# A change to a kernel

A Trainium2 kernel in raw Bass. Each change is traced through the code before it is run; then its result is given, and at the end why.

## The inputs

From the reference program:

~~~python
kernel_name = 'mk_metaformer_d2_conv_nhwc768_r2_d189d4'
~~~

The reference program's inputs, by name, type and shape:

~~~text
x: float32 [1, 32, 32, 384]
L0_conv_qkv_w: float32 [384, 1152]
L0_conv_qkv_b: float32 [1152]
L0_conv_proj_w: float32 [384, 384]
L0_conv_proj_b: float32 [384]
L0_conv_rel_pos_h: float32 [63, 32]
L0_conv_rel_pos_w: float32 [63, 32]
L0_ffn_Wr: float32 [384, 8]
L0_ffn_br: float32 [8]
L0_ffn_Wgu: float32 [8, 384, 768]
L0_ffn_bgu: float32 [8, 768]
L0_ffn_Wd: float32 [8, 384, 384]
L0_ffn_bd: float32 [8, 384]
L1_conv_w_qkv: float32 [640, 384]
L1_conv_w_out: float32 [384, 384]
L1_ffn_Wg_s: float32 [1, 384, 768]
L1_ffn_Wu_s: float32 [1, 384, 768]
L1_ffn_Wd_s: float32 [1, 768, 384]
L1_ffn_Wg_r: float32 [8, 384, 768]
L1_ffn_Wu_r: float32 [8, 384, 768]
L1_ffn_Wd_r: float32 [8, 768, 384]
L1_ffn_W_router: float32 [384, 8]
L1_ffn_expert_bias: float32 [8]
~~~

## The kernel

This version passes the check below. Parts that the changes do not touch are left out, as marked.

~~~python
from contextlib import ExitStack
import concourse.bass as bass
from concourse import mybir
F32 = mybir.dt.float32
F32R = mybir.dt.float32r
I32 = mybir.dt.int32
U32 = mybir.dt.uint32
ACT = mybir.ActivationFunctionType
ALU = mybir.AluOpType
AX = mybir.AxisListType
P = 128
GRID = 32
T = GRID * GRID
NT = T // P
C = 384
KC = C // P
D = 32
G = P // D
QK_SCALE = D ** -0.5
REL_SCALE = D ** 0.5
BANK = 512
HALF = T // BANK
WIN = 7
# ... lines 24 to 29 left out
class Steps:
    def __init__(self, eng, sem):
        self.eng, self.sem, self.n, self.off = eng, sem, 0, None
# ... lines 33 to 38 left out
    def enter(self, turn, per_turn):
        self.first, self.per = self.n, per_turn
        self.off = turn * per_turn
    def leave(self, turns):
        assert self.n - self.first == self.per
        self.off = None
        self.n = self.first + self.per * turns
class Moe:
    def __init__(self, layer, inner, slots):
        self.layer, self.I, self.slots = layer, inner, slots
# ... lines 49 to 51 left out
def build(nc, x, qkv_w, qk_b, v_b, proj_w, proj_b, rel_both, Wr0, br0, Wgu0, bgu0, Wd0, bd0,
          w_qkv1, w_out1, Wg_s, Wu_s, Wd_s, Wg_r, Wu_r, Wd_r, Wr1, br1, out):
    ctx = ExitStack()
    base = [nc.sbuf_base + (-nc.sbuf_base) % 64]
    top = [0]
    def sb(name, shape, dt=F32):
# ... lines 58 to 60 left out
        t = nc.alloc_sbuf_tensor_at(name, shape, dt, offset=base[0])
        base[0] += size + (-size) % 64
        top[0] = max(top[0], base[0])
        return t
    moes = [Moe(0, 384, 4), Moe(1, 768, 2)]
    with ctx:
        def sem(name):
            return ctx.enter_context(nc.semaphore(name))
        X = sb("X", [P, NT, C])
        lane = base[0]
        Xn = sb("Xn", [P, NT, C])
        expS = nc.alloc_sbuf_tensor_at("expS", [P, 4, 2 * BANK], F32, offset=lane)
        k_part0 = nc.alloc_sbuf_tensor_at("k_part0", [P, 2, 2, T], F32R, offset=lane)
        base[0] = lane + 4 * 4 * 2 * BANK
        XnT = sb("XnT", [P, KC, T])
        ident = sb("ident", [P, P])
        before = sb("before", [P, P])
        ones = sb("ones", [P, P])
# ... lines 79 to 85 left out
        mask_const = nc.alloc_sbuf_tensor_at("mask_const", [P, T], F32, offset=base[0])
# ... lines 87 to 111 left out
        shared_base = base[0]
# ... lines 113 to 115 left out
        relh_bd = sb("relh_bd", [P, REL, G])
        relw_bd = sb("relw_bd", [P, REL, G])
        rel_t = sb("rel_t", [P, 2, REL])
        rel_diff = nc.alloc_sbuf_tensor_at("rel_diff", [P, GRID, GRID, G], F32, offset=base[0])
        V = sb("V", [P, NT, C])
        sum_exp = sb("sum_exp", [P, BANK])
        weighted_exp = sb("weighted_exp", [P, BANK])
        nmax = sb("nmax", [P, KC, G * NT])
        nmax_part = sb("nmax_part", [P, 2, G, NT // HALF])
        attT = XnT
        arena = base[0]
        STACK = 4 * G * T
        def at(name, shape, offset, dt=F32):
            size = 4
            for n in shape[1:]:
                size *= n
            assert arena + offset + size <= nc.sbuf_usable_end, (name, arena + offset + size, nc.sbuf_usable_end)
            return nc.alloc_sbuf_tensor_at(name, shape, dt, offset=arena + offset)
        Q_HI, Q_LO, RH_HI, RH_LO, RW_HI, RW_LO = range(6)
        parts0 = at("parts0", [P, KC, 6, T], 0, F32R)
        PARTS = 4 * KC * 6 * T
        QA = [[at("QA00", [P, G, T], PARTS, F32R), at("QA01", [P, G, T], 0, F32R)]]
        KS = [[at("KS00", [P, G, T], PARTS + STACK, F32R), at("KS01", [P, G, T], STACK, F32R)]]
        QB = [[at("QB00", [P, G, T], PARTS + 2 * STACK, F32R), at("QB01", [P, G, T], 2 * STACK, F32R)]]
        zero_src = at("zero_src", [P, C], PARTS)
        q32 = at("q32", [P, KC, T], PARTS + 2 * STACK)
# ... lines 142 to 147 stand in the diff
        gated = [at("gated0", [P, 2, 768], 73728)]
        pre = at("pre", [P, 2, 768], 79872)
        hid = [at("hid0", [P, 2, 384], 86016)]
        hidT = [at("hidT0", [P, 2, 3, P], 89088)]
        ks1 = at("KS10", [P, G, T], 92160, F32R)
        KS.append([ks1, ks1])
        QA.append([at("QA10", [P, G, T], 108544, F32R), at("QA11", [P, G, T], STACK, F32R)])
        QB.append([at("QB10", [P, G, T], 0, F32R), at("QB11", [P, G, T], 2 * STACK, F32R)])
        q_part1 = at("q_part1", [P, KC, 2, T], 3 * STACK, F32R)
        k_part1 = at("k_part1", [P, 2, T], 73728, F32R)
        Wqkv.append(at("Wqkv1", [P, KC, C + 2 * P], 124928))
        Wproj.append(at("Wproj1", [P, KC, C], 128000))
        I1 = moes[1].I
        Wgu.append(at("Wgu1", [P, 2, KC, 2 * I1], 0))
        Wd.append(at("Wd1", [P, 2, I1 // P, C], 36864))
        shared_gu = at("shared_gu", [P, KC, 2 * I1], 55296)
        shared_d = at("shared_d", [P, I1 // P, C], 73728)
        gated.append(at("gated1", [P, 2, I1], 82944))
        hid.append(at("hid1", [P, 2, I1], 89088))
        hidT.append(at("hidT1", [P, 2, I1 // P, P], 95232))
        shared_hidT = at("shared_hidT", [P, I1 // P, T], 82944)
        shared_gate = at("shared_gate", [P, 2, BANK], 107520)
        xn_hi = at("xn_hi", [P, KC, T], 111616, F32R)
        slot_gu, slot_d = 4 * KC * 2 * I1, 4 * (I1 // P) * C
        gu_hi = at("gu_hi", [P, KC, 2 * I1], slot_gu, F32R)
        gu_lo = at("gu_lo", [P, KC, 2 * I1], 2 * (slot_gu + slot_d), F32R)
        assert 2 * 4 * T <= slot_d
        xn_lo = [at(f"xn_lo{kc}", [P, T], 2 * slot_gu + slot_d + 4 * T * kc, F32R) for kc in range(2)]
        xn_lo.append(at("xn_lo2", [P, T], 123904, F32R))
        base[0] = shared_base
# ... lines 178 to 181 left out
        assert base[0] <= arena, (base[0], arena)
        PS = ctx.enter_context(nc.psum_tensor("PS", [P, 8, BANK], F32))
# ... lines 184 to 216 left out
        parts_stored = sem("parts_stored")
# ... lines 218 to 222 left out
        v_biased = sem("v_biased")
        max_psum = sem("max_psum")
        max_done = sem("max_done")
        max_merged = sem("max_merged")
        nmax_psum = sem("nmax_psum")
        nmax_act = sem("nmax_act")
# ... lines 229 to 235 stand in the diff
        proj_dve = sem("proj_dve")
        xs_zeroed = sem("xs_zeroed")
        zero_ready = sem("zero_ready")
        logits_psum = sem("logits_psum")
        logits_act = sem("logits_act")
        route_psum = sem("route_psum")
# ... lines 242 to 279 left out
        PARTS_STORED = KC - 1
        K_DMAS = 2 * G
        def placed(dmas, layer, c):
            return 16 * sum(dmas[la][ch] for la in range(2) for ch in range(KC)
                            if (la, ch) <= (layer, c) and ch % 2 == c % 2)
        JOBS = [2 * KC * HALF + 16, (KC + 1) * HALF]
        def jobs(layer):
            if layer == 0:
                first = [("q", c, half) for half in range(HALF) for c in range(KC)]
                rel = [("relh", n, 0) for n in range(8)] + [("relw", n, 0) for n in range(8)]
                k = [("k", c, half) for c in range(KC) for half in range(HALF)]
                every = first + k[:HALF] + rel + k[HALF:]
# ... lines 292 to 297 left out
        LATE_JOBS = JOBS[0] - 2 * HALF
# ... lines 299 to 309 left out
        def units(layer):
            out = []
            for half in range(HALF):
                for kt in range(NT):
                    lo, hi = (0, NT - 1) if layer == 0 else (kt - 1, kt + 1)
                    lo, hi = max(lo, 4 * half), min(hi, 4 * half + 3)
                    if lo <= hi:
                        out.append((half, kt, (lo - 4 * half) * P, (hi + 1 - 4 * half) * P))
# ... lines 318 to 322 left out
            return parts0[:, :, RW_LO if lo else RW_HI, :].rearrange("p c (n r) -> p c r n", r=GRID)[:, :, 4 * a:4 * a + 4, :], src
        U = [len(units(0)), len(units(1))]
        PV_BEFORE = [0, KC * U[0]]
        TILES = G * NT // HALF
        BLOCKS = KC * HALF
        def pieces(hb):
            return TILES * HALF if 0 < hb < BLOCKS else TILES
# ... lines 330 to 335 stand in the diff
            return (0, T) if layer == 0 else (max(qt - 1, 0) * P, min(qt + 2, NT) * P)
# ... lines 337 to 342 stand in the diff
            if hb % BLOCKS == 0:
                return i, 0, T, 2 * (i % 3)
            if hb < BLOCKS:
                return i // HALF, i % HALF * BANK, (i % HALF + 1) * BANK, 4 + i % 2
            return i, 0, T, 4 + i % 2
        FIRST, TURNS = 2, (ROUTED_BLOCKS - 2 - 3) // 4
        LAST = FIRST + 4 * TURNS
# ... lines 350 to 364 left out
        def _(sp):
# ... lines 366 to 371 left out
            for g in range(G):
# ... lines 373 to 387 left out
            def place_heads(dst, rows, c, kind, done):
                order = "(g p) t -> p g t" if kind == "qk" else "(p g) t -> p g t"
                place(dst, rows.rearrange(order, g=G), done)
            def place_direct(dst, src, kind, done):
                for g in range(G):
                    rows = src[D * g:D * g + D] if kind == "qk" else src[g:P:G]
                    place(dst[:, g, :], rows.bitcast(F32), done)
            def place_same(dst, rows, done):
                place(dst, rows.rearrange("p (a t) -> p a t", a=1).broadcast_to([rows.shape[0], G, T]), done)
# ... lines 397 to 414 left out
            def store_parts(c):
                sp.dma_start(part_rows[c].rearrange("n p t -> p n t"), parts0[:, c].bitcast(F32)).then_inc(parts_stored, 16)
# ... lines 417 to 435 left out
            sp.dma_start(key_rows[0][0:1, :].rearrange("p (a n) -> p a n", n=P),
                         ones[D:D + 1, :].rearrange("p (a n) -> p a n", a=1).broadcast_to([1, T // P, P])).then_inc(const_stored, 16)
# ... lines 438 to 468 left out
            sp.wait_ge(parts_stored, 16 * PARTS_STORED)
# ... lines 470 to 474 left out
            sp.wait_ge(score_psum, 2 * U[0])
# ... lines 476 to 500 left out
            sp.wait_ge(score_psum, 2 * (PV_BEFORE[1] + U[1]))
# ... lines 502 to 511 left out
        def _(pool):
            st = Steps(pool, pool_step)
            st.wait(pool.memset(ident[:, :], 0.0))
            st.wait(pool.affine_select(out=ident[:, :], in_=ident[:, :], compare_op=ALU.not_equal, fill=1.0,
                                       base=0, pattern=[[-1, P]], channel_multiplier=1))
# ... lines 517 to 520 left out
            pool.wait_ge(rel_in, 16 * G)
            for g in range(G):
                rows = slice(D * g, D * g + D)
                st.wait(pool.tensor_scalar(relh_bd[rows, :, g], rel_t[rows, 0, :], REL_SCALE, None, ALU.mult))
                st.wait(pool.tensor_scalar(relw_bd[rows, :, g], rel_t[rows, 1, :], REL_SCALE, None, ALU.mult))
            window = bass.AP(relh_bd, 0, [[relh_bd[:, :, :].ap[0][0], P], [G, GRID], [G, GRID], [1, G]])
            first = relh_bd[:, 0:GRID, :].rearrange("p i (a g) -> p i a g", a=1).broadcast_to([P, GRID, GRID, G])
            st.wait(pool.tensor_tensor(rel_diff[:, :, :, :], window, first, ALU.subtract))
            pool.sem_inc(rel_ready, 1)
            st.wait(pool.memset(ones[:, :], 1.0))
            st.wait(pool.affine_select(out=before[:, :], in_=ones[:, :], compare_op=ALU.is_gt, fill=0.0,
                                       base=0, pattern=[[1, P]], channel_multiplier=-1))
            st.wait(pool.iota(iota_e[:, :], pattern=[[1, E]], base=0, channel_multiplier=0,
                              allow_small_or_imprecise_dtypes=True))
            st.wait(pool.iota(iota_blk[:, :], pattern=[[1, 32]], base=0, channel_multiplier=0,
                              allow_small_or_imprecise_dtypes=True))
            st.wait(pool.iota(thresholds[:, :], pattern=[[P, 8]], base=0, channel_multiplier=0,
# ... lines 538 to 542 left out
            st.wait(pool.affine_select(out=kc[D:2 * D], in_=kc[D:2 * D], compare_op=ALU.not_equal, fill=1.0,
                                       base=-(GRID - 1), pattern=[[1, GRID], [0, GRID]], channel_multiplier=1))
            st.wait(pool.affine_select(out=kc[2 * D:3 * D], in_=kc[2 * D:3 * D], compare_op=ALU.not_equal, fill=1.0,
                                       base=-(GRID - 1), pattern=[[0, GRID], [1, GRID]], channel_multiplier=1))
# ... lines 547 to 549 left out
            for lo, hi, start, slope in ((0, 3, 0, 0), (3, 28, 0, 1), (28, 32, 25, 0)):
                n = hi - lo
                for rows, by_row in ((slice(D, 2 * D), True), (slice(2 * D, 3 * D), False)):
                    view = mc[rows, lo:hi, :] if by_row else mc[rows, :, lo:hi]
                    pat = (lambda s: [[s, n], [0, GRID]]) if by_row else (lambda s: [[0, GRID], [s, n]])
                    st.wait(pool.affine_select(out=view, in_=view, compare_op=ALU.is_ge, fill=MASKED,
                                               base=GRID - 1 - start, pattern=pat(-slope), channel_multiplier=-1))
                    st.wait(pool.affine_select(out=view, in_=view, compare_op=ALU.is_ge, fill=MASKED,
                                               base=start + WIN - 1 - (GRID - 1), pattern=pat(slope),
                                               channel_multiplier=1))
            pool.sem_inc(pool_const, 1)
            for layer in range(2):
                if layer == 0:
                    pool.wait_ge(bias_in, 16 * 2)
                    pool.wait_ge(xn_ready, NT)
                    pool.tensor_tensor(X[:, :, :], X[:, :, :],
                                       p_bias[:, :].rearrange("p (a c) -> p a c", a=1).broadcast_to([P, NT, C]),
                                       ALU.add).then_inc(x_biased, 1)
                    for t in range(NT):
                        pool.wait_ge(v_copied, t + 1)
                        pool.tensor_tensor(V[:, t, :], V[:, t, :], v_bias[:, :], ALU.add).then_inc(v_biased, 1)
                if layer:
                    pool.wait_ge(job_dve, job_number(1, "k", 0))
# ... lines 573 to 588 stand in the diff
                        pool.dma_start(dst_gu[:, :, n * width:(n + 1) * width],
                                       src.rearrange("(k p) n -> p k n", p=P)).then_inc(done, 16)
                    pool.dma_start(dst_d, down.rearrange("(k p) n -> p k n", p=P)).then_inc(done, 16)
                def expert(e, slot):
                    one = lambda w: w[bass.ds(e, 1)].rearrange("a k n -> (a k) n")
                    gate_up, down = ([Wg_r, Wu_r], Wd_r) if layer else ([Wgu0], Wd0)
                    load_weights([one(w) for w in gate_up], one(down), Wgu[layer][:, slot], Wd[layer][:, slot], w_in)
# ... lines 596 to 618 left out
                for q in range(early, m.slots):
                    pool.wait_ge(w_in, W_BEFORE[layer] + q * W_LOAD[layer])
                    pool.wait_ge(shared_psum, HALF * m.IC)
# ... lines 622 to 638 left out
        def _(act):
            def ln_and_transposes(n):
                def root(half):
                    act.wait_ge(var_ready, 2 * n + half + 1)
                    tiles = slice(NT // 2 * half, NT // 2 * (half + 1))
                    act.activation(std[:, tiles], var_eps[:, tiles], ACT.Sqrt).then_inc(std_ready, 1)
                def copy(half, kc):
                    act.wait_ge(xT_psum, 6 * n + 3 * half + kc + 1)
                    act.activation(XnT[:, kc, half * BANK:(half + 1) * BANK], PS[:, 3 * half + kc, :],
                                   ACT.Copy).then_inc(xT_act, 1)
# ... lines 649 to 656 left out
            for layer in range(2):
# ... lines 658 to 660 left out
                for n, (kind, a, b) in enumerate(jobs(layer)):
                    act.wait_ge(job_psum, JOBS[0] * layer + n + 1)
                    bank = job_bank(layer, n)
                    cols = slice(b * BANK, (b + 1) * BANK)
                    if kind == "q":
# ... lines 666 to 669 left out
                        else:
                            act.activation(q_part(1, a, False)[:, cols], PS[:, bank, :], ACT.Copy).then_inc(hi_act, 1)
                        continue
                    if kind == "k":
# ... lines 674 to 678 left out
                        else:
                            act.activation(k_part(1, a, False)[:, cols], PS[:, bank, :], ACT.Copy).then_inc(hi_act, 1)
                        continue
                    dst, src = rel_views(kind, False, a, bank)
                    act.activation(dst, src, ACT.Copy).then_inc(hi_act, 1)
                base = PV_BEFORE[layer]
                def copy_rows(c, half, pair):
                    hb = BLOCKS * layer + HALF * c + half
                    if pair == 0:
                        act.wait_ge(nmax_psum, hb + 1)
                        act.wait_ge(b_in[c % 2], placed(B_DMAS, layer, c))
                    rows = 1 if layer == 0 else D
                    for g in (2 * pair, 2 * pair + 1):
# ... lines 692 to 713 stand in the diff
                if layer == 0:
                    act.wait_ge(k_stored, 16 * 2)
                per_half = U[layer] // HALF
                for c in range(KC):
                    for unit, (half, kt, lo, hi) in enumerate(units(layer)):
# ... lines 719 to 730 stand in the diff
                    act.wait_ge(shared_in, 16 * 3)
                    for f in chunks:
                        act.activation(chunk_of(gu_hi, f), chunk_of(shared_gu, f), ACT.Copy).then_inc(gu_hi_ready, 1)
                if layer:
                    round_weights(range(1))
                for half in range(HALF):
                    cols = slice(half * BANK, (half + 1) * BANK)
                    if layer:
                        if half:
                            act.wait_ge(xT_dve, 2 * (2 * layer + 2))
                        for kc in range(KC):
                            act.wait_ge(xT_act, 4 * (2 * layer + 1) + 3 + half)
                            act.activation(xn_hi[:, kc, cols], XnT[:, kc, cols], ACT.Copy).then_inc(xn_hi_ready, 1)
# ... lines 744 to 753 left out
                if layer:
                    for n in range(HALF * m.IC):
# ... lines 756 to 759 left out
                act.activation(warm[:, :], ones[:, 0:1], ACT.Silu if layer else ACT.Sigmoid)
                def copy_xT(b, par):
# ... lines 762 to 764 left out
                    act.activation(xbT[:, par].rearrange("p k n -> p (k n)"), PS[:, 6, 0:C], ACT.Copy).then_inc(bT_act, 1)
# ... lines 766 to 776 left out
                def copy_hT(b, par):
# ... lines 778 to 780 left out
                    act.activation(hidT[layer][:, par, 0:3].rearrange("p k n -> p (k n)"),
                                   PS[:, 3 * par, 0:3 * P], ACT.Copy).then_inc(hT_copied, 1)
# ... lines 783 to 794 left out
        def _(dve):
            st = Steps(dve, dve_step)
            def normalise(n, half, eps):
                tiles = range(NT // 2 * half, NT // 2 * (half + 1))
                ts = slice(tiles[0], tiles[-1] + 1)
                for t in tiles:
                    last = dve.bn_aggr(mv[:, t, :], stats[:, t, :])
                st.wait(last)
                dve.tensor_scalar(var_eps[:, ts], mv[:, ts, 1], eps, None, ALU.add).then_inc(var_ready, 1)
                dve.wait_ge(std_ready, 2 * n + half + 1)
                st.wait(dve.reciprocal(rstd[:, ts], std[:, ts]))
                for t in tiles:
                    dve.tensor_scalar(Xn[:, t, :], X[:, t, :], mv[:, t, 0:1], rstd[:, t:t + 1],
                                      ALU.subtract, ALU.mult).then_inc(xn_ready, 1)
            def copy_transposes(n):
                for kc in (1, 2):
                    dve.wait_ge(xT_psum, 6 * n + 3 + kc + 1)
                    dve.tensor_copy(XnT[:, kc, BANK:2 * BANK], PS[:, 3 + kc, :]).then_inc(xT_dve, 1)
# ... lines 813 to 817 left out
            for layer in range(2):
                if layer == 0:
                    for t in range(NT):
                        statistics(t, x_in[t // 2], 16)
                        if t % (NT // 2) == NT // 2 - 1:
                            normalise(0, t // (NT // 2), 1e-6)
# ... lines 824 to 826 left out
                for n, (kind, a, b) in enumerate(jobs(layer)):
                    bank = job_bank(layer, n)
                    cols = slice(b * BANK, (b + 1) * BANK)
                    dve.wait_ge(hi_act, JOBS[0] * layer + n + 1)
                    if kind in ("q", "k"):
# ... lines 832 to 834 left out
                        dve.scalar_tensor_tensor(part(layer, a, True)[:, cols], PS[:, bank, :], bias,
                                                 part(layer, a, False)[:, cols].bitcast(F32), ALU.add,
                                                 ALU.subtract).then_inc(job_dve, 1)
                    else:
                        dst, src = rel_views(kind, True, a, bank)
                        hi, _ = rel_views(kind, False, a, bank)
                        dve.tensor_tensor(dst, src, hi.bitcast(F32), ALU.subtract).then_inc(job_dve, 1)
                def maxima(hb, some):
                    for i in some:
                        j, k0, k1, bank = piece_place(hb, i)
                        c, g, qt = tile_of(hb, j)
                        lo, hi = keys_of(layer, qt)
# ... lines 847 to 849 left out
                        elif layer == 0:
                            src, dst = PS[:, bank, :], nmax_part[:, i % HALF, g, qt % (NT // HALF):qt % (NT // HALF) + 1]
                        else:
                            src, dst = PS[:, bank, 0:hi - lo], nmax[:, c, NT * g + qt:NT * g + qt + 1]
                        dve.tensor_reduce(dst, src, axis=AX.XY if hb == 0 else AX.X,
                                          op=ALU.max, negate=True).then_inc(max_done, 1)
                def merge(hb):
                    c, half = hb // HALF % KC, hb % HALF
                    dst = nmax[:, c, :].rearrange("p (g h n) -> p g h n", g=G, h=HALF)[:, :, half, :]
# ... lines 859 to 872 stand in the diff
                                merge(hb + 1)
                        if v == ROWS_AT[layer] and hb > first_block:
                            reciprocals(hb - 1, 1)
                reciprocals(end_block - 1, TAIL_CUTS)
                m = moes[layer]
                for t in range(NT):
# ... lines 879 to 881 left out
                    dve.tensor_tensor(X[:, t, :], X[:, t, :], PS[:, t, 0:C], ALU.add).then_inc(proj_dve, 1)
                    statistics(t, proj_dve, NT * layer + t + 1)
                    if t % (NT // 2) == NT // 2 - 1:
                        normalise(2 * layer + 1, t // (NT // 2), 1e-5)
                copy_transposes(2 * layer + 1)
                if layer:
                    for half in range(HALF):
                        cols = slice(half * BANK, (half + 1) * BANK)
# ... lines 890 to 909 left out
                dve.tensor_tensor(picked[:, :, :], chosen[:, 0], chosen[:, 1], ALU.add).then_inc(picked_ready, 1)
                dve.wait_ge(exp_gap, layer + 1)
                st.wait(dve.tensor_scalar(weight[:, 0, :], weight[:, 1, :], 1.0, None, ALU.add))
                st.wait(dve.reciprocal(weight[:, 0, :], weight[:, 0, :]))
                st.wait(dve.tensor_tensor(weight[:, 1, :], weight[:, 1, :], weight[:, 0, :], ALU.mult))
# ... lines 915 to 918 left out
                for r, shift in enumerate((1, 2, 4)):
                    src, dst = tile_cum[r], tile_cum[r + 1]
                    dve.tensor_copy(dst[:, 0:shift], src[:, 0:shift])
                    st.wait(dve.tensor_tensor(dst[:, shift:], src[:, shift:], src[:, :NT - shift], ALU.add))
                st.wait(dve.tensor_tensor(over[:, :, :], tile_cum[3][:, NT - 1, :].rearrange("p (e a) -> p e a", a=1).broadcast_to([P, E, 8]),
                                          thresholds[:, :].rearrange("p (a k) -> p a k", a=1).broadcast_to([P, E, 8]), ALU.is_gt))
                st.wait(dve.tensor_reduce(blk_cum[0][:, :], over[:, :, :], axis=AX.X, op=ALU.add))
                for r, shift in enumerate((1, 2, 4)):
                    src, dst = blk_cum[r], blk_cum[r + 1]
                    dve.tensor_copy(dst[:, 0:shift], src[:, 0:shift])
                    st.wait(dve.tensor_tensor(dst[:, shift:], src[:, shift:], src[:, :E - shift], ALU.add))
                st.wait(dve.tensor_tensor(start_row[:, :], blk_cum[3][:, :], blk_cum[0][:, :], ALU.subtract))
                st.wait(dve.tensor_scalar(start_row[:, :], start_row[:, :], float(P), None, ALU.mult))
                st.wait(dve.tensor_tensor(place[:, :, :], tile_cum[3][:, :, :], tile_cum[0][:, :, :], ALU.subtract))
                st.wait(dve.tensor_tensor(place[:, :, :], place[:, :, :], rank, ALU.add))
                st.wait(dve.tensor_tensor(place[:, :, :], place[:, :, :],
                                          start_row[:, :].rearrange("p (a e) -> p a e", a=1).broadcast_to([P, NT, E]), ALU.add))
                for k in range(TOP):
                    last = dve.tensor_tensor(place_k[:, k], place[:, :, :], chosen[:, k], ALU.mult)
                st.wait(last)
                st.wait(dve.tensor_reduce(row_f[:, :, :], place_k[:, :, :, :], axis=AX.X, op=ALU.add))
# ... lines 940 to 943 left out
                st.wait(dve.tensor_reduce(ord_f[:, 0:nr], blk_ge[:, 0:nr], axis=AX.X, op=ALU.add))
# ... lines 945 to 949 left out
                if layer:
                    for n in range(HALF * m.IC):
                        half, f = n // m.IC, n % m.IC
                        dve.wait_ge(shared_silu, n + 1)
                        dve.tensor_tensor(shared_hidT[:, f, half * BANK:(half + 1) * BANK], shared_gate[:, n % 2, :],
                                          PS[:, 2 * (n % 3) + 1, :], ALU.mult).then_inc(shared_hid, 1)
                    for t in range(NT):
                        dve.wait_ge(shared_y, t + 1)
                        dve.tensor_tensor(X[:, t, :], X[:, t, :], PS[:, 3 + t % 3, 0:C], ALU.add).then_inc(shared_added, 1)
# ... lines 959 to 964 left out
                def hidden(b, par):
                    I = m.I
                    if layer:
# ... lines 968 to 970 left out
                        dve.tensor_tensor(hid[layer][:, par, 0:I], gated[layer][:, par, 0:I], flat(3 * par, 3)[:, I:2 * I],
                                          ALU.mult).then_inc(hid_done, 1)
# ... lines 973 to 977 left out
                    st.wait(dve.tensor_tensor(pre[:, par, 0:2 * I], flat(3 * par, 2)[:, 0:2 * I],
                                              bgu[:, bass.ds(s, 1), :].rearrange("p a n -> p (a n)"), ALU.add))
# ... lines 980 to 984 left out
                    st.wait(dve.tensor_tensor(gated[layer][:, par, I:2 * I], gated[layer][:, par, 0:I], pre[:, par, 0:I], ALU.mult))
                    dve.scalar_tensor_tensor(hid[layer][:, par, 0:I], pre[:, par, I:2 * I], 1.0, gated[layer][:, par, I:2 * I],
                                             ALU.add, ALU.mult).then_inc(hid_done, 1)
                def stored_before(b, par):
                    return b * 8 + (layer * 16 * ((m.blocks + 1 - par) // 2) - 8 * par)
                def copy_y(b, par):
# ... lines 991 to 997 left out
                    else:
                        dve.tensor_tensor(yb[:, par, :], PS[:, 7, 0:C],
                                          bd[:, bass.ds(q % m.slots, 1), :].rearrange("p a n -> p (a n)"), ALU.add).then_inc(y_dve, 1)
# ... lines 1001 to 1021 left out
                for t in range(NT):
                    dve.wait_ge(got_in[t % 4], 64 * layer + 32 * (t // 4 + 1))
                    st.wait(dve.scalar_tensor_tensor(X[:, t, :], got[:, t % 4, 0, :], weight[:, 0, t:t + 1], X[:, t, :],
                                                     ALU.mult, ALU.add))
                    dve.scalar_tensor_tensor(X[:, t, :], got[:, t % 4, 1, :], weight[:, 1, t:t + 1], X[:, t, :],
                                             ALU.mult, ALU.add).then_inc(added, 1)
                    if layer == 0:
                        statistics(t, added, t + 1)
                        if t % (NT // 2) == NT // 2 - 1:
                            normalise(2, t // (NT // 2), 1e-6)
        @block.tensor
        def _(pe):
            pe.wait_ge(ident_ready, 1)
            def run_jobs(layer, first, end):
                pe.wait_ge(wq_in[layer], 16)
                for n, (kind, a, b) in list(enumerate(jobs(layer)))[first:end]:
# ... lines 1038 to 1040 left out
                    elif n >= 8:
                        evacuated(pe, layer, n - 8)
                    if kind in ("q", "k"):
# ... lines 1044 to 1046 left out
                        for kc in range(KC):
                            last = pe.matmul(PS[:, bank, :], Wqkv[layer][:, kc, col:col + P], XnT[:, kc, b * BANK:(b + 1) * BANK],
                                             start=kc == 0, stop=kc == KC - 1)
                    else:
                        if a == 0 and kind == "relh":
                            evacuated(pe, layer, HALF * KC - 1)
                            pe.wait_ge(rel_ready, 1)
                        for r in range(4):
# ... lines 1055 to 1058 left out
                            last = pe.matmul(PS[:, bank, r * KC * GRID:(r + 1) * KC * GRID].rearrange("p (c n) -> p c n", c=KC),
                                             table.rearrange("p j g -> p (j g)"), rhs, start=r == 0, stop=r == 3, skip_group_check=True)
                    last.then_inc(job_psum, 1)
            def transposes(n):
                layer = n // 2
                for half in range(HALF):
# ... lines 1065 to 1074 left out
                    if n % 2:
                        pe.wait_ge(const_in, 16 * 4)
                        pe.wait_ge(proj_dve, NT * layer + 7 + half)
                        for kc in range(KC):
                            last = pe.matmul(PS[0:E, 6 + half, :], router_w[:, layer, kc, :], XnT[:, kc, half * BANK:(half + 1) * BANK],
                                             start=kc == 0, stop=kc == KC - 1)
                        last.then_inc(logits_psum, 1)
                    elif half == 0:
                        run_jobs(layer, 0, EARLY_JOBS[layer])
            for layer in range(2):
# ... lines 1085 to 1099 left out
                def max_piece(hb, i):
                    j, k0, k1, bank = piece_place(hb, i)
                    c, g, qt = tile_of(hb, j)
                    number = max_before(hb) + i
                    lo, hi = keys_of(layer, qt)
                    lo, hi = max(lo, k0), min(hi, k1)
                    if hb % BLOCKS == 0:
                        if i >= 3:
                            pe.wait_ge(max_done, number - 2)
                    else:
                        if i == 0:
                            pe.wait_ge(nmax_act, 2 * hb)
                        pe.wait_ge(max_done, number if i == 0 else number - 1)
                    for k in range(lo, hi, BANK):
                        n = min(k + BANK, hi) - k
                        last = pe.matmul(PS[:, bank + (k - lo) // BANK, 0:n], QA[layer][c % 2][:, g, qt * P:(qt + 1) * P],
                                         KS[layer][c % 2][:, g, k:k + n], start=True, stop=True)
                    last.then_inc(max_psum, 1)
                def maxima_rows(hb):
                    if 0 < hb < BLOCKS:
# ... lines 1120 to 1122 left out
                    for n in range(NT // HALF):
                        for g in range(G):
                            c, column = hb // HALF % KC, NT * g + hb % HALF * (NT // HALF) + n
                            last = pe.matmul(PS[D * g:D * g + D, 4, n * P:(n + 1) * P],
                                             nmax[:, c, column:column + 1].broadcast_to([P, D]), ident[:, :],
                                             start=n == 0, stop=n == NT // HALF - 1, skip_group_check=True)
                    last.then_inc(nmax_psum, 1)
                def scores(c, u, pair):
                    half, kt, lo, hi = units(layer)[u]
                    use = 2 * (PV_BEFORE[layer] + U[layer] * c + u) + pair
                    if u % (U[layer] // 2) == 0:
                        pe.wait_ge(nmax_act, 2 * (BLOCKS * layer + HALF * c + half) + pair + 1)
                    if use >= 2:
                        pe.wait_ge(exp_done, use - 1)
                    for j in range(2):
                        g = 2 * pair + j
                        keys = KS[layer][c % 2][:, g, kt * P:(kt + 1) * P]
                        queries = slice(half * BANK + lo, half * BANK + hi)
                        pe.matmul(PS[:, 2 * pair + j, lo:hi], keys, QA[layer][c % 2][:, g, queries],
                                  start=True, stop=False)
# ... lines 1143 to 1168 stand in the diff
                for i in range(TILES):
                    max_piece(first_block, i)
                    if i % 2 == 1:
                        values(i // 2)
                maxima_rows(first_block)
                scores(0, 0, 0)
# ... lines 1175 to 1178 left out
                for c in range(KC):
                    for u in range(U[layer]):
                        half, v = u // (U[layer] // 2), u % (U[layer] // 2)
                        coming = first_block + HALF * c + half + 1
                        last_block = coming == first_block + BLOCKS
# ... lines 1184 to 1187 left out
                        after = (c, u + 1) if u + 1 < U[layer] else (c + 1, 0)
                        if after[0] < KC:
                            scores(*after, 0)
                        for i in some[:per]:
                            max_piece(coming, i)
                        if v == ROWS_AT[layer] and not last_block:
                            maxima_rows(coming)
                        if after[0] < KC:
                            scores(*after, 1)
# ... lines 1197 to 1205 stand in the diff
                        pe.wait_ge(wproj_in, 16 * (layer + 1))
                    for kc in range(KC):
                        last = pe.matmul(PS[:, t, 0:C], attT[:, kc, t * P:(t + 1) * P], Wproj[layer][:, kc, :],
                                         start=kc == 0, stop=kc == KC - 1)
                    last.then_inc(proj_psum, 1)
                m = moes[layer]
# ... lines 1212 to 1216 left out
                def ranks():
# ... lines 1218 to 1220 left out
                    pe.matmul(PS[:, 7, NT * E:2 * NT * E], ones[:, :], pk, start=True, stop=True).then_inc(rank_psum, 1)
# ... lines 1222 to 1224 left out
                else:
                    for n in range(HALF * m.IC):
                        half, f = n // m.IC, n % m.IC
                        cols = slice(half * BANK, (half + 1) * BANK)
# ... lines 1229 to 1232 left out
                        for up in range(2):
                            hidden = slice(up * m.I + f * P, up * m.I + (f + 1) * P)
# ... lines 1235 to 1241 left out
                    pe.wait_ge(shared_hid, HALF * m.IC)
# ... lines 1243 to 1258 left out
                def gate_up(b, par):
# ... lines 1260 to 1264 left out
                    for lo in range(0, width, BANK):
                        n = min(BANK, width - lo)
                        for kc in range(KC):
                            last = pe.matmul(PS[:, 3 * par + lo // BANK, 0:n], xbT[:, par, kc, :],
# ... lines 1269 to 1330 left out
~~~

## The check

Each version is built for the chip and then run in the instruction-level simulator with its race detector on. The run must end, and the outputs must be finite and agree with the reference within bounds. A version can fail by a data race, a semaphore race, a deadlock, NaN or inf, wrong values, a read of memory that it has not written, or a refusal by the build. The simulator fills memory that was never written with NaN and refuses most reads of bytes that still belong to an earlier tile. The race detector takes semaphore waits and drains, with what follows from them, as order. Queue order serves between TensorE's matmuls and transposes, except in the row-tile case below; on another engine it does not order a compute instruction's write after an earlier compute instruction's read, whatever the distance. It also counts as data races, when nothing orders them, two engines on one PSUM bank and 32-partition quadrant, reads included; two matmuls from different row tiles of one tiling mode into one bank and quadrant; and two Pool instructions in which different Q7 cores both read or both write the same 16 partitions, the cores being counted from each operand's start partition. A wait on an engine's compute instruction covers its earlier compute instructions. Most reads of SBUF or PSUM bytes last written under another tensor's name are refused, padding included.

## Change 1, to the kernel above

~~~diff
--- before.py
+++ after.py
@@ -142,6 +142,10 @@
         key_const = at("key_const", [P, T], PARTS + 2 * STACK + 4 * KC * T)
         Wqkv = [at("Wqkv0", [P, KC, 3 * C], PARTS + 3 * STACK)]
         Wproj = [at("Wproj0", [P, KC, C], PARTS + 3 * STACK)]
+        sum_exp2 = at("sum_exp2", [P, BANK], PARTS + 3 * STACK + 4 * KC * C)
+        weighted_exp2 = at("weighted_exp2", [P, BANK], PARTS + 3 * STACK + 4 * KC * C + 4 * BANK)
+        exp_acc = at("exp_acc", [P, 2, G, BANK], 2 * PARTS // KC)
+        expS2 = at("expS2", [P, 2, 2 * BANK], 2 * PARTS // KC + 4 * 2 * G * BANK)
         Wgu, Wd = [at("Wgu0", [P, 4, KC, 768], 0)], [at("Wd0", [P, 4, 3, C], 36864)]
         bgu = at("bgu", [P, 4, 768], 55296)
         bd = at("bd", [P, 4, C], 67584)
@@ -229,7 +233,11 @@
         score_psum = sem("score_psum")
         exp_done = sem("exp_done")
         pv_done = sem("pv_done")
-        pv_copied = sem("pv_copied")
+        added_dve = sem("added_dve")
+        added_pool = sem("added_pool")
+        sums_psum = sem("sums_psum")
+        weighted_copied = sem("weighted_copied")
+        sums_copied = sem("sums_copied")
         inverted = sem("inverted")
         normalised = sem("normalised")
         proj_psum = sem("proj_psum")
@@ -330,6 +338,7 @@
         def max_before(hb):
             return sum(pieces(n) for n in range(hb))
         TAIL_CUTS = 4
+        SUMS_AT = [2, 0]
         TILE_UNITS = [6, 3]
         ROWS_AT = [6, 3]
         def keys_of(layer, qt):
@@ -337,6 +346,20 @@
         def pieces_at(hb, v):
             n, count = TILE_UNITS[hb // BLOCKS], pieces(hb)
             return range(count * v // n, count * (v + 1) // n) if v < n else range(0)
+        def exp_tile(layer, c, u):
+            n = (U[0] * c + u) % 3 if layer == 0 else u % 2
+            return expS2[:, :, :] if n == 2 else expS[:, 2 * n:2 * n + 2, :]
+        def norm_buffers(hb):
+            return (sum_exp2, weighted_exp2) if hb < BLOCKS and hb % 2 else (sum_exp, weighted_exp)
+        PER_HALF = U[0] // HALF
+        def adds_of(hb):
+            return PER_HALF - 1 if hb < BLOCKS - 1 else PER_HALF - 2
+        def adds_through(hb, v):
+            return sum(adds_of(n) for n in range(hb)) + min(max(v, 1), adds_of(hb))
+        def dve_heads(hb):
+            return 1 if hb < BLOCKS - 1 else 2
+        def normalised_before(hb):
+            return (BLOCKS - 1 + TAIL_CUTS) * (hb // BLOCKS) + hb % BLOCKS
         def tile_of(hb, j):
             return hb // HALF % KC, j // (NT // HALF), hb % HALF * (NT // HALF) + j % (NT // HALF)
         def piece_place(hb, i):
@@ -573,16 +596,44 @@
                     for dst, src in ((KS[1][0][0:D], k_part(1, 0, False)), (KS[1][0][3 * D:P], k_part(1, 0, True))):
                         for g in range(G):
                             pool.dma_start(dst[:, g, :].bitcast(F32), src[D * g:D * g + D].bitcast(F32)).then_inc(k_in[1], 16)
-                for hb in range(BLOCKS):
-                    cuts = TAIL_CUTS if hb == BLOCKS - 1 else 1
+                def accumulate(hb, v):
+                    if v == 0 or v > adds_of(hb):
+                        return
+                    c, u, first = hb // HALF, hb % HALF * PER_HALF + v, dve_heads(hb)
+                    if v == 1 and hb == 0:
+                        pool.wait_ge(parts_stored, 16 * PARTS_STORED)
+                    if v == 1 and hb >= 2:
+                        pool.wait_ge(sums_psum, hb - 1)
+                    if v > 1:
+                        pool.wait_ge(added_pool, adds_through(hb, v) - 1)
+                    for pair in range(2):
+                        if pair == 0 and first == 2:
+                            continue
+                        g0 = max(2 * pair, first)
+                        heads = slice(g0 % 2 * BANK, 2 * BANK)
+                        acc = exp_acc[:, hb % 2, g0:2 * pair + 2, :].rearrange("p g n -> p (g n)")
+                        pool.wait_ge(exp_done, 2 * (PER_HALF * hb + v) + pair + 1)
+                        older = exp_tile(0, c, u - 1)[:, pair, heads] if v == 1 else acc
+                        last = pool.tensor_tensor(acc, older, exp_tile(0, c, u)[:, pair, heads], ALU.add)
+                    last.then_inc(added_pool, 1)
+                def normalise(hb, cuts):
                     n = BANK // cuts
+                    sums, weighted = norm_buffers(hb)
+                    pool.wait_ge(weighted_copied, hb + 1)
                     for i in range(cuts):
-                        pool.wait_ge(inverted, (BLOCKS - 1 + TAIL_CUTS) * layer + hb + i + 1)
+                        pool.wait_ge(inverted, normalised_before(hb) + i + 1)
                         at_half = hb % HALF * BANK + i * n
-                        pool.tensor_tensor(attT[:, hb // HALF, at_half:at_half + n], weighted_exp[:, i * n:(i + 1) * n],
-                                           sum_exp[:, i * n:(i + 1) * n], ALU.mult).then_inc(normalised, 1)
+                        pool.tensor_tensor(attT[:, hb // HALF % KC, at_half:at_half + n], weighted[:, i * n:(i + 1) * n],
+                                           sums[:, i * n:(i + 1) * n], ALU.mult).then_inc(normalised, 1)
+                for hb in range(BLOCKS * layer, BLOCKS * (layer + 1)):
+                    if layer == 0:
+                        for v in range(PER_HALF):
+                            accumulate(hb, v)
+                    if hb > BLOCKS * layer:
+                        normalise(hb - 1, 1)
+                normalise(BLOCKS * (layer + 1) - 1, TAIL_CUTS)
                 m = moes[layer]
-                pool.wait_ge(pv_done, PV_BEFORE[layer] + KC * U[layer])
+                pool.wait_ge(sums_psum, BLOCKS * (layer + 1))
                 def load_weights(gate_up, down, dst_gu, dst_d, done):
                     for n, src in enumerate(gate_up):
                         width = 2 * m.I // len(gate_up)
@@ -692,22 +743,37 @@
                         last = act.activation(QB[layer][c % 2][D:D + rows, g, half * BANK:(half + 1) * BANK],
                                               PS[D * g:D * g + rows, 4, :], ACT.Copy)
                     last.then_inc(nmax_act, 1)
-                def unit_exp(c, unit, par, lo, hi, pair):
+                def unit_exp(c, unit, lo, hi, pair):
                     act.wait_ge(score_psum, unit * 2 + (2 * base + c * (2 * U[layer]) + pair + 1))
-                    if pair == 0 and not (layer == 0 and c == 0 and unit < 2):
-                        act.wait_ge(pv_done, unit + (c * U[layer] + base - 1))
-                    act.activation(expS[:, 2 * par + pair, :].rearrange("p (b n) -> p b n", b=2)[:, :, lo:hi],
+                    number = c * U[layer] + unit
+                    if pair == 0 and layer:
+                        act.wait_ge(pv_done, base + number - 1)
+                    elif pair == 0 and number >= 3:
+                        hb, v = divmod(number - 3, PER_HALF)
+                        act.wait_ge(pv_done, number - 2)
+                        act.wait_ge(added_dve, adds_through(hb, v))
+                        act.wait_ge(added_pool, adds_through(hb, v))
+                    elif pair == 0 and number == 2:
+                        act.wait_ge(parts_stored, 16 * PARTS_STORED)
+                    act.activation(exp_tile(layer, c, unit)[:, pair, :].rearrange("p (b n) -> p b n", b=2)[:, :, lo:hi],
                                    PS[:, 2 * pair:2 * pair + 2, lo:hi], ACT.Exp, scale=QK_SCALE).then_inc(exp_done, 1)
                 v_width = C if layer == 0 else P
                 for t in range(NT):
                     act.wait_ge(v_psum, NT * layer + t + 1)
                     act.activation(V[:, t, 0:v_width], PS[:, 6 + t % 2, 0:v_width], ACT.Copy).then_inc(v_copied, 1)
-                def copy_sums(c, half):
-                    act.wait_ge(pv_done, PV_BEFORE[layer] + U[layer] * c + U[layer] // 2 * (half + 1))
-                    if layer or c or half:
-                        act.wait_ge(normalised, (BLOCKS - 1 + TAIL_CUTS) * layer + HALF * c + half)
-                    act.activation(sum_exp[:, :], PS[:, 7, :], ACT.Copy).then_inc(pv_copied, 1)
-                    act.activation(weighted_exp[:, :], PS[:, 6, :], ACT.Copy).then_inc(pv_copied, 1)
+                def buffers_free(hb):
+                    kept = 2 if layer == 0 else 1
+                    if hb >= kept:
+                        act.wait_ge(normalised, normalised_before(hb - kept + 1))
+                def copy_weighted(hb):
+                    c, half = hb // HALF % KC, hb % HALF
+                    act.wait_ge(pv_done, base + U[layer] * c + U[layer] // 2 * (half + 1))
+                    buffers_free(hb)
+                    act.activation(norm_buffers(hb)[1][:, :], PS[:, 6, :], ACT.Copy).then_inc(weighted_copied, 1)
+                def copy_sums(hb):
+                    act.wait_ge(sums_psum, hb + 1)
+                    buffers_free(hb)
+                    act.activation(norm_buffers(hb)[0][:, :], PS[:, 7, :], ACT.Copy).then_inc(sums_copied, 1)
                 act.activation(warm[:, :], ones[:, 0:1], ACT.Exp)
                 copy_rows(0, 0, 0)
                 copy_rows(0, 0, 1)
@@ -719,12 +785,16 @@
                         v = unit % per_half
                         next_rows = v == per_half - 1 and HALF * c + half + 1 < BLOCKS
                         for pair in range(2):
-                            unit_exp(c, unit, unit % 2, lo, hi, pair)
+                            unit_exp(c, unit, lo, hi, pair)
                             if next_rows:
                                 copy_rows(c + half, 1 - half, pair)
+                        hb = BLOCKS * layer + HALF * c + half
                         if v == 0 and (c or half):
-                            copy_sums(c - (half == 0), 1 - half)
-                copy_sums(KC - 1, 1)
+                            copy_weighted(hb - 1)
+                        if v == SUMS_AT[layer] and (c or half):
+                            copy_sums(hb - 1)
+                copy_sums(BLOCKS * (layer + 1) - 1)
+                copy_weighted(BLOCKS * (layer + 1) - 1)
                 m = moes[layer]
                 ln_and_transposes(2 * layer + 1)
                 def round_weights(chunks):
@@ -859,14 +929,31 @@
                     dve.wait_ge(max_done, max_before(hb + 1))
                     dve.tensor_tensor(dst, nmax_part[:, 0], nmax_part[:, 1], ALU.min).then_inc(max_merged, 1)
                 def reciprocals(hb, cuts):
-                    dve.wait_ge(pv_copied, 2 * (hb + 1))
-                    n = BANK // cuts
+                    dve.wait_ge(sums_copied, hb + 1)
+                    n, sums = BANK // cuts, norm_buffers(hb)[0]
                     for i in range(cuts):
-                        dve.reciprocal(sum_exp[:, i * n:(i + 1) * n], sum_exp[:, i * n:(i + 1) * n]).then_inc(inverted, 1)
+                        dve.reciprocal(sums[:, i * n:(i + 1) * n], sums[:, i * n:(i + 1) * n]).then_inc(inverted, 1)
+                def accumulate(hb, v):
+                    if v == 0 or v > adds_of(hb):
+                        return
+                    c, u = hb // HALF, hb % HALF * PER_HALF + v
+                    heads = dve_heads(hb)
+                    acc = exp_acc[:, hb % 2, 0:heads, :].rearrange("p g n -> p (g n)")
+                    dve.wait_ge(exp_done, 2 * (PER_HALF * hb + v) + 1)
+                    if v == 1 and hb == 0:
+                        dve.wait_ge(parts_stored, 16 * PARTS_STORED)
+                    if v == 1 and hb >= 2:
+                        dve.wait_ge(sums_psum, hb - 1)
+                    if v > 1:
+                        dve.wait_ge(added_dve, adds_through(hb, v) - 1)
+                    older = exp_tile(0, c, u - 1)[:, 0, 0:heads * BANK] if v == 1 else acc
+                    dve.tensor_tensor(acc, older, exp_tile(0, c, u)[:, 0, 0:heads * BANK], ALU.add).then_inc(added_dve, 1)
                 first_block, end_block = BLOCKS * layer, BLOCKS * (layer + 1)
                 maxima(first_block, range(TILES))
                 for hb in range(first_block, end_block):
                     for v in range(U[layer] // HALF):
+                        if layer == 0:
+                            accumulate(hb, v)
                         if hb + 1 < end_block:
                             maxima(hb + 1, pieces_at(hb + 1, v))
                             if layer == 0 and v == TILE_UNITS[0] - 1:
@@ -1143,26 +1230,44 @@
                         last = pe.matmul(PS[:, 2 * pair + j, lo:hi], keys, QB[layer][c % 2][:, g, queries],
                                          start=False, stop=True)
                     last.then_inc(score_psum, 1)
-                def probabilities(u, g):
+                def probabilities(c, u, g):
                     half, kt, lo, hi = units(layer)[u]
-                    return expS[:, 2 * (u % 2) + g // 2, (g % 2) * BANK + lo:(g % 2) * BANK + hi]
+                    return exp_tile(layer, c, u)[:, g // 2, (g % 2) * BANK + lo:(g % 2) * BANK + hi]
                 def weighted(c, u):
                     half, kt, lo, hi = units(layer)[u]
                     first, last_one = u % (U[layer] // 2) == 0, (u + 1) % (U[layer] // 2) == 0
                     pe.wait_ge(exp_done, 2 * (PV_BEFORE[layer] + U[layer] * c + u + 1))
                     if first and (layer or c or half):
-                        pe.wait_ge(pv_copied, 2 * (2 * (KC * layer + c) + half))
+                        pe.wait_ge(weighted_copied, 2 * (KC * layer + c) + half)
                     for g in range(G):
                         vcol = P * c + D * g if layer == 0 else D * g
-                        pe.matmul(PS[D * g:D * g + D, 6, lo:hi], V[:, kt, vcol:vcol + D], probabilities(u, g),
-                                  start=first, stop=last_one, skip_group_check=True)
+                        last = pe.matmul(PS[D * g:D * g + D, 6, lo:hi], V[:, kt, vcol:vcol + D], probabilities(c, u, g),
+                                         start=first, stop=last_one, skip_group_check=True)
+                    last.then_inc(pv_done, 1)
                 def sums(c, u):
                     half, kt, lo, hi = units(layer)[u]
                     first, last_one = u % (U[layer] // 2) == 0, (u + 1) % (U[layer] // 2) == 0
+                    if first:
+                        pe.wait_ge(sums_copied, 2 * (KC * layer + c) + half)
                     for g in range(G):
-                        last = pe.matmul(PS[D * g:D * g + D, 7, lo:hi], ones[:, 0:D], probabilities(u, g),
+                        last = pe.matmul(PS[D * g:D * g + D, 7, lo:hi], ones[:, 0:D], probabilities(c, u, g),
                                          start=first, stop=last_one, skip_group_check=True)
-                    last.then_inc(pv_done, 1)
+                    if last_one:
+                        last.then_inc(sums_psum, 1)
+                def totals(hb):
+                    end = hb == BLOCKS - 1
+                    pe.wait_ge(added_dve, adds_through(hb, PER_HALF))
+                    pe.wait_ge(added_pool, adds_through(hb, PER_HALF))
+                    if hb:
+                        pe.wait_ge(sums_copied, hb)
+                    for g in range(G):
+                        last = pe.matmul(PS[D * g:D * g + D, 7, :], ones[:, 0:D], exp_acc[:, hb % 2, g, :],
+                                         start=True, stop=not end, skip_group_check=True)
+                    if end:
+                        for g in range(G):
+                            last = pe.matmul(PS[D * g:D * g + D, 7, :], ones[:, 0:D], probabilities(KC - 1, U[0] - 1, g),
+                                             start=False, stop=True, skip_group_check=True)
+                    last.then_inc(sums_psum, 1)
                 pe.wait_ge(a_in[0], placed(A_DMAS, layer, 0))
                 pe.wait_ge(k_in[layer], 16 * K_DMAS)
                 first_block = BLOCKS * layer
@@ -1197,9 +1302,14 @@
                         for i in some[per:2 * per]:
                             max_piece(coming, i)
                         weighted(c, u)
-                        sums(c, u)
+                        if layer:
+                            sums(c, u)
+                        elif v == 1 and (c or half):
+                            totals(HALF * c + half - 1)
                         for i in some[2 * per:]:
                             max_piece(coming, i)
+                if layer == 0:
+                    totals(BLOCKS - 1)
                 for t in range(NT):
                     pe.wait_ge(normalised, (BLOCKS - 1 + TAIL_CUTS) * layer + (BLOCKS - 1 if t < NT // HALF else BLOCKS + t - NT // HALF))
                     if t == 0:
~~~

### Trace

1. Hunks in order.
 - 142: aliases sum_exp2, weighted_exp2, exp_acc, expS2.
 - 229: pv_copied goes; added_dve, added_pool, sums_psum, weighted_copied, sums_copied come.
 - 330/337: helpers for tiles, buffers and counts.
 - 573 (Pool): accumulate, normalise, and the gate before expert loads.
 - 692/719 (Act): a three-deep exp ring in layer 0; split copies of banks 6 and 7.
 - 859 (Vector): reciprocals per buffer, accumulate.
 - 1143/1197 (PE): pv_done moves to `weighted`; `totals` replaces layer 0's per-unit `sums`.

2. Bytes.
 - PARTS = 4·3·6·1024 = 73728 and `2 * PARTS // KC` = 49152. exp_acc is 16384 bytes, 49152..65536; expS2 is 8192, 65536..73728. Together they are exactly parts0 for c = 2. QA01, KS01 and QB01 end at 49152.
 - sum_exp2 is 127488..129536 and weighted_exp2 129536..131584, inside Wqkv0 (122880..136704) and past Wproj0's end at 127488. No arena growth.

3. Who still reads the old bytes?
 - PARTS_STORED is 2. QA01 lies over parts0 c = 0 and 1, and QA00 is reused for c = 2, so the two chunks passing through DRAM are 1 and 2. The store calls themselves are left out.
 - Act waits `parts_stored` 32 at number 2, its first expS2 write; Vector and Pool do so at hb 0, v 1, their first exp_acc write. Two DMAs give exactly 32, so 32 means both landed.
 - For Wqkv0, Act has waited every `job_psum` and every `v_psum` before any copy to the new buffers. Closed.

4. Later tenants.
 - Wd0 (36864..55296), bgu and bd (to 73728) lie over exp_acc and expS2. Pool's `sums_psum` wait of 6 means totals(5) is complete, and that waited for both adders. The bias loads are in left-out lines; bgu and bd are indexed by slot (`q % m.slots`), which points to loading per expert after this gate, but it is not printed.
 - Wqkv1 starts at 124928, inside Wproj0, so a correct old load must follow the projection, whose t = 7 waits normalised 9, after the last read of sum_exp2. That DMA's wait is also left out.

5. Counts. U[0] = 16, so PER_HALF = 8. adds_of is 7 for hb 0..4 and 6 for hb 5, 41 in all.
 - hb 0, v 1: tiles 0 and 1 are added into exp_acc; adds_through = 1. v 7 gives 7. hb 1, v 0 gives 8, the add that reads unit 8 as `older`. Right.
 - Heads: Vector has g 0; Pool has g 1 (`slice(512, 1024)`, acc 1:2) and g 2..3 (`slice(0, 1024)`, acc 2:4). At hb 5 Vector has g 0..1 and Pool skips pair 0. Every head is written before being read.
 - Block 5 leaves out unit 7; `totals(5)` adds it by `probabilities(KC - 1, U[0] - 1, g)` with start=False. Each g starts its own 32-partition quadrant of bank 7, and the Trainium skill's PSUM page says start clears only the bank on quadrants written, so no group loses its bits.

6. Exp ring, layer 0. Number 3 overwrites tile 0: it waits pv_done 1, added_dve 1, added_pool 1. Number 10 reuses unit 7: pv_done 8 and both adders at 7. Number 47 reuses 44, hb 5 v 4: 39 adds. Pool increments only on its last instruction of a unit, and that wait covers the pair 0 add. Pair 1 inherits the waits of pair 0. Adder reads wait `exp_done` 2n + 1 for Vector (pair 0) and 2n + pair + 1 for Pool. All agree.

7. Accumulator hazards. The in-place update at v > 1 waits the engine's own previous add, as required between Pool or Vector instructions. hb 2 overwrites slot 0: `sums_psum` 1 means totals(0) has read it; the own-engine hazard is ordered by the wait of hb 1, v 2 on count 8. Both Pool operands start at partition 0, so each Q7 core stays on its own partitions. All operands are SBUF, so Pool touches no PSUM.

8. In layer 1, does moving pv_done before `sums` free an expS tile too early? Exp n waits pv_done base + n - 1, which covers weighted(n-2) but not sums(n-2). It also waits score_psum for unit n. Those scores are issued in iteration n-1, after sums(n-2) in iteration n-2, and a wait on an engine's compute instruction covers its earlier compute instructions. For n = 2: sums(0), then scores(2), then the exp. U[1] is even, so parity carries across c. The early increment is harmless.

9. Banks 6 and 7. weighted's first unit waits weighted_copied hb; totals(hb) waits sums_copied hb; layer 1 sums does likewise. V copies from these banks precede the exps in Act's queue, and PE waits those exps. Projection t = 6 and 7 wait normalised 8 and 9, after both copies of block 5. No engine meets another on a bank.

10. Norm buffers. normalised_before(2) = 2, (6) = 9, (7) = 10; layer 0 increments 5 + 4 = 9. Copy hb 2 waits normalised 1, freeing hb 0's buffer; hb 5 waits 4, freeing hb 3's; hb 6 waits 9; hb 7 waits 10. Pool waits weighted_copied hb + 1 and the matching `inverted`, which itself follows sums_copied. Tail cuts: hb 5 waits inverted 6..9. Right.

11. Deadlock, middle block hb = 2.
 - PE unit v 1 runs totals(1), needing adds of block 1's unit 7 and sums_copied 1. Act made that copy in block 1 at v 2.
 - Act's copy_sums(1) at v 2 follows totals(1). PE reaches totals only after scores for v 2, which need the v 1 exps, already free to run.
 - Vector's reciprocals(1) at v 6 come after. Pool's accumulate(2,1) follows normalise(0), whose reciprocal was at block 1, v 6.
 - Act's v 3 exp needs Pool's add v 1, which needs only exp v 1 and sums_psum 1.
 - Vector's accumulate(2,v) needs exp (v, pair 0); PE's max pieces at v already sit behind scores(v+1, 0), which wait for that same exp. No cycle.
 - End: totals(5) waits 41 adds and sums_copied 5; Act's copy_sums(5) precedes copy_weighted(5), neither of which PE awaits first.
 - Layer 1: copy_weighted(6) in block 7 needs normalised 9, then sums waits sums_copied 7, issued at v 0. Proceeds.

12. Reuse of expS by Xn: Vector writes Xn after proj_psum, and PE got there after totals(5), which waited both adders. Ordered.

13. No fault is established. The riskiest new access is Act's overwrite of a ring tile read by PE, Vector and Pool; `act.wait_ge(added_pool, adds_through(hb, v))` with its two neighbours closes it. The remaining doubt is the left-out bias and Wqkv1 load gates. A pass is expected.

Verdict before the run: it passes the check (chance of passing: 82 in 100).

### Result

The version passed the check. It also gave the right result on a Trainium2 chip.

## Why change 1 passed

A near version failed with a data race:

~~~text
RaceCondition: Single-core race (core 0)
WRITE(exp_acc_124) without proper synchronization with prior op READ(parts0_110) that updates parts_stored to 32, but this WRITE only waited on parts_stored >= 0. The prior op is SDMA packets on HWDGE queue of SP (qSPDynamicHW) engines 0,1,2,3,4,5,6,7,8,9,10,11,12,13,14,15 (#66 on engine 0).
Prior Instruction I-241 :  SP DMACopy out=[dt.float32@part_rows_set+1572864:[[1024, 128], [131072, 6], [1, 1024]]] in=[dt.float32@parts0_110_set+12288:[[18432, 128], [1024, 6], [1, 1024]]] queue=qSPDynamicHW mode=Copy oob_is_err=True cce_op=AluOpType.bypass single_packet=False ant_dge_precooked=True  update:S[parts_stored]+=16
[cut]
~~~

From that version to this one (the hunks that bear on the fault; 2 others are left out):

~~~diff
--- before.py
+++ after.py
@@ -601,4 +601,6 @@
                         return
                     c, u, first = hb // HALF, hb % HALF * PER_HALF + v, dve_heads(hb)
+                    if v == 1 and hb == 0:
+                        pool.wait_ge(parts_stored, 16 * PARTS_STORED)
                     if v == 1 and hb >= 2:
                         pool.wait_ge(sums_psum, hb - 1)
@@ -935,4 +941,6 @@
                     acc = exp_acc[:, hb % 2, 0:heads, :].rearrange("p g n -> p (g n)")
                     dve.wait_ge(exp_done, 2 * (PER_HALF * hb + v) + 1)
+                    if v == 1 and hb == 0:
+                        dve.wait_ge(parts_stored, 16 * PARTS_STORED)
                     if v == 1 and hb >= 2:
                         dve.wait_ge(sums_psum, hb - 1)
~~~

The change most easily breaks where new tiles take bytes that a DMA may still be reading. `exp_acc` at `2 * PARTS // KC` (49152 to 65536) and `expS2` (65536 to 73728) together are exactly `parts0` for c = 2. `store_parts` reads that chunk by DMA and adds 16 to `parts_stored`.

The first writes of `exp_acc` are the adds of Vector and Pool at hb 0, v 1. On both engines `wait_ge(parts_stored, 16 * PARTS_STORED)`, which is 32, stands before that add. Act waits for the same 32 at number 2, before its first write of `expS2`.

The near version lacked the wait on Vector and Pool. Its message names that pair: a WRITE of `exp_acc` against the READ of `parts0` by I-241, which brings `parts_stored` to 32, with the writer having waited only on `parts_stored >= 0`. The source offset 12288 is 2 · 6 · 1024 elements, so chunk c = 2. The message does not say which of the two engines wrote.

The Trainium skill's DMA page supplies the rule: only the full completion count shows that a DMA has finished. Two other hunks between the versions are not printed here; the message names `exp_acc`, `parts0` and `parts_stored`.

The trace in hindsight. The forecast was right. Step 3 decided it: it placed the `parts_stored` wait of 32 on Act at number 2 and on Vector and Pool at hb 0, v 1, before their first writes.

Step 10 traced the waits on the norm buffers: hb 2 waits normalised 1, hb 6 waits 9, hb 7 waits 10; these recount.

Step 11 is right where it says "Vector's reciprocals(1) at v 6 come after": `reciprocals(hb - 1, 1)` runs at `ROWS_AT[0]` = 6 in block 2.

Step 3 is false in one detail: `QA01`, at 0 to 16384, lies inside `parts0` c = 0 (0 to 24576) and does not reach c = 1; `KS01` and `QB01` do. The waits that the step names are not affected.

Step 4 rested on left-out lines for the bias and `Wqkv1` loads. The pass settles both doubts for the simulator, and the correct chip result agrees with it.

To carry over. When a new tile is laid over bytes that an outgoing DMA reads, check that every compute engine making a first write there is ordered after that read, by a wait for the DMA's full completion count or by something else that shows the read finished; a wait on one writer does not by itself cover the others.
